# A change to a kernel

A Trainium2 kernel in raw Bass. Each change is traced through the code before it is run; then its result is given, and at the end why.

## The inputs

From the reference program:

~~~python
kernel_name = 'mk_prb_d1_jaxref_r8_612c96'
~~~

The reference program's inputs, by name, type and shape:

~~~text
L0_attn_x: float32 [16, 512, 128]
L0_attn_W_B: float32 [128, 128]
L0_attn_b_B: float32 [128]
L0_attn_W_C: float32 [128, 128]
L0_attn_b_C: float32 [128]
L0_attn_W_dt1: float32 [128, 32]
L0_attn_b_dt1: float32 [32]
L0_attn_W_dt2: float32 [32, 128]
L0_attn_b_dt2: float32 [128]
L0_attn_omega_base: float32 [128]
L0_attn_D: float32 [128]
L0_attn_W_out: float32 [128, 128]
L0_attn_b_out: float32 [128]
L0_ffn_W1: float32 [8, 128, 512]
L0_ffn_b1: float32 [8, 512]
L0_ffn_W2: float32 [8, 512, 128]
L0_ffn_b2: float32 [8, 128]
L0_ffn_Wg: float32 [128, 8]
L0_ffn_bg: float32 [8]
~~~

## The kernel

This version passes the check below. Parts that the changes do not touch are left out, as marked.

~~~python
from contextlib import ExitStack
import concourse.bass as bass
from concourse import mybir
ALU = mybir.AluOpType
ACT = mybir.ActivationFunctionType
F32 = mybir.dt.float32
F16 = mybir.dt.float16
BF16 = mybir.dt.bfloat16
I32 = mybir.dt.int32
U32 = mybir.dt.uint32
AX = mybir.AxisListType.X
RMAX = bass.bass_isa.ReduceOp.max
P = 128
B, SEQ, D = 16, 512, 128
TOK = B * SEQ
TPB = SEQ // P
T = B * TPB
E, FF, K = 8, 512, 2
CH = FF // P
RANK = 32
TILE = 512
GROUPS = TILE // P
N_TILES = K * TOK // TILE + E - 1
ROWS = N_TILES * TILE
ROW = D + 1
NOWHERE = 65535
ROUND = 1.5 * 2.0 ** 23
TWO_PI = 6.283185
U = 4
def need(eng, sem, count):
    if isinstance(count, int) and count <= 0:
        return
    eng.wait_ge(sem, count)
def steps(eng, n, body, unroll=U, peel=1, between=None, done=0):
    for j in range(done, peel * unroll):
        body(j // unroll, j % unroll)
    if between:
        between()
    with eng.Fori(peel, n // unroll) as k:
        for q in range(unroll):
            body(k, q)
    for j in range(n // unroll * unroll, n):
        body(j // unroll, j % unroll)
def program(nc, x, W_B, b_B, W_C, b_C, W_dt1, b_dt1, W_dt2, b_dt2, omega, D_skip, W_out, b_out,
            W1, b1, W2, b2, Wg, bg, out):
    with ExitStack() as ctx:
        def sb(name, shape, dt=F32):
            return ctx.enter_context(nc.sbuf_tensor(name, shape, dt))
        def sem(name):
            return ctx.enter_context(nc.semaphore(name))
        grouped = nc.dram_tensor("grouped", (ROWS, ROW), F32, kind="Internal").ap()
        expert_out = nc.dram_tensor("expert_out", (K * TOK, D), F32, kind="Internal").ap()
# ... lines 53 to 55 left out
        ps = ctx.enter_context(nc.psum_tensor("ps", [P, 8, 512], F32))
        acc = sb("acc", [P, T, D])
        row = sb("row", [P, T, ROW])
# ... lines 59 to 64 left out
        ident = sb("ident", [P, P])
        before = sb("before", [P, P], BF16)
# ... lines 67 to 70 left out
        wG = sb("wG", [P, E])
        wdt1 = sb("wdt1", [P, RANK])
        wdt1T = sb("wdt1T", [RANK, P])
        wdt2 = sb("wdt2", [RANK, P])
        wdt = sb("wdt", [P, P])
        cols = sb("cols", [P, 8])
        bout = sb("bout", [P, D])
        skip = sb("skip", [P, D])
        bgate = sb("bgate", [P, E])
        b1rows = sb("b1rows", [E * CH, P])
        b1T = sb("b1T", [P, E * CH])
        b2diag = sb("b2diag", [P, TPB, D])
        pT = sb("pT", [P, U, P])
        pTs = sb("pTs", [P, P])
# ... lines 85 to 100 left out
        lg = sb("lg", [P, T, E])
        pr = sb("pr", [P, T, E])
        gw = sb("gw", [P, T, E])
        g1 = sb("g1", [P, T, E])
        g2 = sb("g2", [P, T, E])
        stats = g2[:].rearrange("p t e -> p (t e)")[:, 0:T * 6].rearrange("p (t c) -> p t c", c=6)
        mask16 = sb("mask16", [P, T, E], BF16)
        mx = sb("mx", [P, T])
        sm = sb("sm", [P, T])
        m12 = sb("m12", [P, K, T])
        gk = sb("gk", [P, K, T])
        den = sb("den", [P, T])
        den0 = sb("den0", [P, T])
# ... lines 114 to 117 left out
        skipped = [v[:].rearrange("p t e -> p (t e)").rearrange("p (j d) -> p j d", j=TPB) for v in (lg, pr, gw, g1)]
# ... lines 119 to 125 left out
        def flat(v):
            return v[:].rearrange("p a b -> p (a b)")
# ... lines 128 to 137 left out
        def cut(v, at, n, dt=F32):
            words = n * (2 if dt == F16 else 4) // 4
            w = v[:, at[0]:at[0] + words]
            at[0] += words
            return w.bitcast(dt) if dt != F32 else w
        spent, at, at_spent = row[:].rearrange("p t c -> p (t c)"), [0], [0]
# ... lines 144 to 156 left out
        consts_in, w_in, b2_in, pads_out = sem("consts_in"), sem("w_in"), sem("b2_in"), sem("pads_out")
        pool_const, dve_const = sem("pool_const"), sem("dve_const")
        pe_setup, dve_setup, act_setup = sem("pe_setup"), sem("dve_setup"), sem("act_setup")
        passed = sem("passed")
        stats_done, moment, var_done, rstd_done, xn_done = (sem(n) for n in (
            "stats_done", "moment", "var_done", "rstd_done", "xn_done"))
        turned, xnT2_done, xnT_done, logits_done = (sem(n) for n in (
            "turned", "xnT2_done", "xnT_done", "logits_done"))
        row_done, skip_done, bout_done, bias_done = (sem(n) for n in (
            "row_done", "skip_done", "bout_done", "bias_done"))
        gate, gate_max, gate_exp, gate_mask, ranked, p_ready, p_turned, pT_done, pos_ready, tile_ready = (
            sem(n) for n in ("gate", "gate_max", "gate_exp", "gate_mask", "ranked", "p_ready", "p_turned",
                             "pT_done", "pos_ready", "tile_ready"))
        dest_done, scattered = sem("dest_done"), [sem("scattered0"), sem("scattered1")]
        topsq_done = sem("topsq_done")
        sumsq_done, maxsq_done, scales_done, scale_step, b1max_done = (sem(n) for n in (
# ... lines 173 to 188 left out
        N_CONSTS = 15
        LOADS = 4
        SPL = B // LOADS
        @block.sync
        def _(sp):
            def load_x(i):
                sp.dma_start(acc[:, i * SPL * TPB:(i + 1) * SPL * TPB, :].rearrange("p (b j) d -> p b j d", j=TPB),
                             x_seq[:, i * SPL:(i + 1) * SPL]).then_inc(x_in[i], 16)
# ... lines 197 to 208 left out
            sp.dma_start(grouped.rearrange("(p r) c -> p r c", p=P),
                         padrow[:, None, :].to_broadcast([P, ROWS // P, ROW])).then_inc(pads_out, 16)
            sp.wait_ge(scattered[0], 16 * T)
            sp.wait_ge(scattered[1], 16 * T)
            sp.wait_ge(pads_out, 16)
            def load(k, q):
                j = k * U + q
                need(sp, goes_done, j - U + 1)
                need(sp, xt_done, j - U + 1)
                sp.dma_start(xs[q], grouped[bass.ds(j * TILE, TILE), :].rearrange("(h p) c -> p h c", p=P)
                             ).then_inc(xs_in[q], 16)
# ... lines 220 to 228 left out
                             ).then_inc(back_in[b % (B // 2)], 16)
        @block.gpsimd
        def _(pool):
            nc.gpsimd.memset(ident[:], 0.0)
            nc.gpsimd.memset(ones16[:], 1.0)
            nc.gpsimd.memset(zeros[:], 0.0)
            nc.gpsimd.memset(minus_half[:], -0.5)
            nc.gpsimd.memset(padrow[:], 0.0)
            nc.gpsimd.iota(desc[:], pattern=[[-1, E]], base=E, channel_multiplier=0,
                           allow_small_or_imprecise_dtypes=True)
            nc.gpsimd.iota(jrow[:], pattern=[[1, N_TILES]], base=0, channel_multiplier=0,
                           allow_small_or_imprecise_dtypes=True)
            nc.gpsimd.memset(b2diag[:], 0.0).then_inc(pool_const, 1)
            pool.wait_ge(pool_const, 1)
            nc.gpsimd.affine_select(out=ident[:], in_=ident[:], compare_op=ALU.not_equal, fill=1.0, base=0,
                                    pattern=[[-1, P]], channel_multiplier=1)
            nc.gpsimd.affine_select(out=before[:], in_=ones16[:], compare_op=ALU.is_gt, fill=0.0, base=0,
                                    pattern=[[1, P]], channel_multiplier=-1)
            nc.gpsimd.iota(padrow[:, D:ROW].bitcast(I32), pattern=[[0, 1]], base=NOWHERE,
                           channel_multiplier=0).then_inc(pool_const, 1)
            pool.wait_ge(pool_const, 2)
            def first(k, q):
                t = bass.ds(k * U * TPB, U * TPB)
                pool.wait_ge(var_done, k + 1)
                nc.gpsimd.tensor_tensor(rstd[:, t], vare[:, t], minus_half[:], ALU.pow).then_inc(rstd_done, 1)
            def add_bias(k, q):
                b = k * U + q
                ts = bass.ds(b * TPB, TPB)
                pool.wait_ge(xn_done, TPB * (b + 1))
                pool.sem_inc(passed, 1)
                nc.gpsimd.tensor_tensor(acc[:, ts, :], acc[:, ts, :], bout[:, None, :].to_broadcast([P, TPB, D]),
                                        ALU.add).then_inc(bout_done, 1)
                pool.wait_ge(bout_done, b + 1)
                pool.wait_ge(skip_done, b + 1)
                pool.sem_inc(passed, 1)
                nc.gpsimd.tensor_tensor(acc[:, ts, :], acc[:, ts, :], skipped[q], ALU.add).then_inc(bias_done, 1)
            first(0, 0)
            first(1, 0)
            pool.wait_ge(consts_in, 16 * N_CONSTS)
            add_bias(0, 0)
            add_bias(0, 1)
            first(2, 0)
            add_bias(0, 2)
            add_bias(0, 3)
            first(3, 0)
            steps(pool, B, add_bias, done=U)
            pool.wait_ge(topsq_done, 1)
            nc.gpsimd.partition_all_reduce(maxsq[:], topsq[:], P, RMAX).then_inc(maxsq_done, 1)
            pool.wait_ge(b1max_done, 1)
            nc.gpsimd.partition_all_reduce(b1max[:], b1m[:], P, RMAX).then_inc(maxsq_done, 1)
            for w, (hi, lo) in enumerate(((w1h, w1l), (w2h, w2l))):
                pool.wait_ge(w_high, w + 1)
                nc.gpsimd.tensor_tensor(lo[:], wst[:, w, :], hi[:], ALU.subtract).then_inc(w_low, 1)
            for c in range(K):
                if c:
                    pool.wait_ge(scattered[0], 16 * T)
                nc.gpsimd.iota(row[:, :, D].bitcast(I32).rearrange("p (b j) -> p b j", j=TPB),
                               pattern=[[SEQ, B], [1, TPB]], base=c * TOK, channel_multiplier=TPB
                               ).then_inc(dest_done, 1)
                pool.wait_ge(dest_done, c + 1)
                if c == 0:
                    pool.wait_ge(pads_out, 16)
                    pool.wait_ge(pos_ready, 1)
                for t in range(T):
                    nc.gpsimd.indirect_dma_start(
                        grouped, bass.IndirectOffsetOnAxis(ap=pos[:, c, t:t + 1].bitcast(U32), axis=0),
                        row[:, t, :], None,
                        bounds_check=ROWS - 1, oob_is_err=False).then_inc(scattered[c], 16)
            def scatter(k, q):
                j, u = k * U + q, q % 2
                pool.wait_ge(y_done, j + 1)
                pool.wait_ge(goes_done, j + 1)
                pool.sem_inc(passed, 1)
                for h in range(GROUPS):
                    nc.gpsimd.indirect_dma_start(
                        expert_out, bass.IndirectOffsetOnAxis(ap=goes[:, q, h:h + 1].bitcast(U32), axis=0),
                        ysb[u][:, h, :], None, bounds_check=K * TOK - 1, oob_is_err=False).then_inc(y_out[u], 16)
            steps(pool, N_TILES, scatter)
        @block.tensor
        def _(pe):
            pe.wait_ge(consts_in, 16 * N_CONSTS)
            pe.wait_ge(pool_const, 2)
            nc.tensor.transpose(ps[0:RANK, 0, 0:P], wdt1[:], ident[:])
            nc.tensor.transpose(ps[:, 1, 0:E * CH], b1rows[:], ident[0:E * CH, 0:E * CH]).then_inc(pe_setup, 1)
            pe.wait_ge(act_setup, 1)
            nc.tensor.matmul(ps[:, 2, 0:P], wdt1T[:], wdt2[:], start=True, stop=True)
            nc.tensor.matmul(ps[:, 3, 0:1], wdt2[:], cols[0:RANK, 2:3], start=True, stop=True).then_inc(pe_setup, 1)
            pe.wait_ge(act_setup, 4)
            def logits(k, q):
                b, u = k * U + q, q % 2
                pe.wait_ge(xnT2_done, b + 1)
                for j in range(TPB):
                    mm = nc.tensor.matmul(ps[:, 2, bass.ds((b * TPB + j) * E, E)], xnT2[:, u, j:SEQ:TPB], wG[:],
                                          start=True, stop=True, skip_group_check=True)
                mm.then_inc(logits_done, 1)
            def turn(k, q):
                b, u = k * U + q, q % 2
                need(pe, xnT_done, b - 1)
                pe.wait_ge(xn_done, TPB * (b + 1))
                for j in range(TPB):
                    mm = nc.tensor.transpose(ps[:, u, j * P:(j + 1) * P], xn2[:, u, j, :], ident[:])
                mm.then_inc(turned, 1)
                if isinstance(k, int) and k == 0 and q == 0:
                    return
                logits(*((k, q - 1) if q else (k - 1, U - 1)))
            steps(pe, B, turn)
            logits(B // U - 1, U - 1)
            pe.wait_ge(gate_mask, 1)
            nc.tensor.matmul(ps[:, 3, :], before[:], mask16[:].rearrange("p t e -> p (t e)"), start=True, stop=True)
            nc.tensor.matmul(ps[:, 4, :], ones16[:], mask16[:].rearrange("p t e -> p (t e)"), start=True, stop=True
                             ).then_inc(ranked, 1)
            pe.wait_ge(p_ready, 1)
            for g in range(U):
                mm = nc.tensor.transpose(ps[:, 5, g * P:(g + 1) * P],
                                         gw[:, g * 16:(g + 1) * 16, :].rearrange("p t e -> p (t e)"), ident[:])
            mm.then_inc(p_turned, 1)
            def z(k, q):
                b, u = k * U + q, q % 2
                need(pe, relz_done, b - 1)
                need(pe, absz_done, b - 1)
                nc.tensor.matmul(ps[:, u, :], wdt[:], xnT[:, bass.ds(b, 1), :].rearrange("p a s -> p (a s)"),
                                 start=True, stop=True).then_inc(z_done, 1)
            pe.wait_ge(xnT_done, B)
            steps(pe, B, z)
            pe.wait_ge(b2_in, 16 * (T // U))
            pe.wait_ge(bias_done, B)
            pe.wait_ge(pos_ready, 1)
            def project(k, q):
                b, u = k * U + q, q % 2
                need(pe, acc_done, b - 1)
                if q == 0:
                    pe.wait_ge(pTs_done, k + 1)
                bank = ps[:, 6 + u, :]
                rows = slice(q * TPB * E, (q + 1) * TPB * E)
                nc.tensor.matmul(bank, pTs[rows, :], b2diag[rows].rearrange("p j d -> p (j d)"),
                                 start=True, stop=False, skip_group_check=True)
                nc.tensor.matmul(bank, ident[:], acc[:, bass.ds(b * TPB, TPB), :].rearrange("p j d -> p (j d)"),
                                 start=False, stop=False, skip_group_check=True)
                pe.wait_ge(ret_done, b + 1)
                for j in range(TPB):
                    mm = nc.tensor.matmul(ps[:, 6 + u, j * D:(j + 1) * D], ret[:, u, j:SEQ:TPB], wO[:],
                                          start=False, stop=(j == TPB - 1), skip_group_check=True)
                mm.then_inc(out_done, 1)
            def write_read(k, q):
                b, u = k * U + q, q % 2
                need(pe, content_done, b - 1)
                need(pe, ret_done, b - 1)
                xb = xnT[:, bass.ds(b, 1), :].rearrange("p a s -> p (a s)")
                nc.tensor.matmul(ps[:, 2 + u, :], wB[:], xb, start=True, stop=True)
                nc.tensor.matmul(ps[:, 4 + u, :], wC[:], xb, start=True, stop=True).then_inc(bc_done, 1)
                if isinstance(k, int) and k == 0 and q == 0:
                    return
                project(*((k, q - 1) if q else (k - 1, U - 1)))
            steps(pe, B, write_read)
            def turn_tile(k, q):
                j, u = k * U + q, q % 2
                pe.wait_ge(xs_in[q], 16 * (k + 1))
                for h in range(GROUPS):
                    mm = nc.tensor.transpose(ps[:, u, h * P:(h + 1) * P], xs[q][:, h, 0:D], ident[:])
                mm.then_inc(xt_done, 1)
            def weights_of(k, q):
                return pe.value_load(tile_column[0:1, bass.ds(k * U + q, 1)], min_val=0, max_val=(E - 1) * FF)
            def layer1(k, q, w0):
                j, u = k * U + q, q % 2
                pe.wait_ge(xl_done, j + 1)
                need(pe, gelu_done, CH * j)
                for c in range(CH):
                    o = ps[:, 2 + c, :]
                    hi, lo = (w[:, bass.ds(w0 + c * P, P)] for w in (w1h, w1l))
                    nc.tensor.matmul(o, hi, xh[q], start=True, stop=False)
                    nc.tensor.matmul(o, hi, xl[q], start=False, stop=False)
                    nc.tensor.matmul(o, lo, xh[q], start=False, stop=True).then_inc(l1_done, 1)
            def layer2(k, q, w0):
                j, u = k * U + q, q % 2
                pe.wait_ge(hl_done, CH * (j + 1))
                for h in range(GROUPS):
                    o = ps[:, 6 + u, h * D:(h + 1) * D]
                    for c in range(CH):
                        hi, lo = (w[:, bass.ds(w0 + c * D, D)] for w in (w2h, w2l))
                        a, b = (v[u][:, c, h * P:(h + 1) * P] for v in (hh, hl))
                        nc.tensor.matmul(o, a, hi, start=(c == 0), stop=False, skip_group_check=True)
                        nc.tensor.matmul(o, a, lo, start=False, stop=False, skip_group_check=True)
                        mm = nc.tensor.matmul(o, b, hi, start=False, stop=(c == CH - 1), skip_group_check=True)
                mm.then_inc(l2_done, 1)
            column = [None, None]
            def tile_step(k, q):
# ... lines 415 to 420 left out
                next_column = None if last else weights_of(k, q + 1)
                if not (isinstance(k, int) and k * U + q + 2 >= N_TILES):
                    turn_tile(*((k, q + 2) if q + 2 < U else (k + 1, q + 2 - U)))
                if not (isinstance(k, int) and k == 0 and q == 0):
                    layer2(*((k, q - 1) if q else (k - 1, U - 1)), column[0])
                column[:] = column[1], next_column
            turn_tile(0, 0)
            turn_tile(0, 1)
            project(B // U - 1, U - 1)
            pe.wait_ge(w_low, 2)
            pe.wait_ge(w_high, 2)
            pe.wait_ge(tile_ready, 1)
            steps(pe, N_TILES, tile_step)
            layer2((N_TILES - 1) // U, (N_TILES - 1) % U, column[0])
        @block.scalar
        def _(act):
            def col(i, v, n=P):
                act.dma_start(cols[0:n, i:i + 1], v.rearrange("(a b) -> a b", b=1)).then_inc(consts_in, 16)
            for i, v, n in ((0, b_B, P), (1, b_C, P), (2, b_dt1, RANK), (3, b_dt2, P), (4, omega, P)):
                col(i, v, n)
            for dst, src in ((wB, W_B), (wC, W_C), (wO, W_out), (wG, Wg), (wdt1, W_dt1), (wdt2, W_dt2)):
                act.dma_start(dst[:], src).then_inc(consts_in, 16)
            act.dma_start(b1rows[:], b1.rearrange("e (c f) -> (e c) f", f=P)).then_inc(consts_in, 16)
            act.dma_start(bout[:], b_out.partition_broadcast(P)).then_inc(consts_in, 16)
            act.dma_start(skip[:], D_skip.partition_broadcast(P)).then_inc(consts_in, 16)
            act.dma_start(bgate[:], bg.partition_broadcast(P)).then_inc(consts_in, 16)
            act.wait_ge(pe_setup, 1)
            nc.scalar.copy(wdt1T[:], ps[0:RANK, 0, 0:P]).then_inc(act_setup, 1)
            nc.scalar.copy(b1T[:], ps[:, 1, 0:E * CH]).then_inc(act_setup, 1)
            act.wait_ge(pe_setup, 2)
            nc.scalar.copy(wdt[:], ps[:, 2, 0:P]).then_inc(act_setup, 1)
            nc.scalar.activation(cols[:, 5:6], ps[:, 3, 0:1], ACT.Identity, bias=cols[:, 3:4]).then_inc(act_setup, 1)
            def keep(k, q):
                b, u = k * U + q, q % 2
                act.wait_ge(turned, b + 1)
                need(act, logits_done, b - 1)
                nc.scalar.copy(row[:, bass.ds(b * TPB, TPB), 0:D], xn2[:, u]).then_inc(row_done, 1)
                t = ps[:, u, :].rearrange("p (j n) -> p n j", j=TPB)
                nc.scalar.copy(xnT2[:, u, :].rearrange("p (n j) -> p n j", j=TPB), t).then_inc(xnT2_done, 1)
                nc.scalar.copy(xnT[:, bass.ds(b, 1), :].rearrange("p a (n j) -> p (a n) j", j=TPB), t
                               ).then_inc(xnT_done, 1)
                if not (isinstance(k, int) and k == 0):
                    square(b - U)
            def square(piece):
                nc.scalar.activation(squares[:, bass.ds(piece, 1), :].rearrange("p a n -> p (a n)"),
                                     shared[:, bass.ds(piece * SEQ, SEQ)], ACT.Square,
                                     accum_out=sumsq[:, bass.ds(piece, 1)]).then_inc(sumsq_done, 1)
            def weights_in():
                act.wait_ge(w_in, 32)
            steps(act, B, keep, between=weights_in)
            for piece in range(B - U, B):
                square(piece)
            act.wait_ge(gate_max, 1)
            nc.scalar.activation(pr[:], lg[:], ACT.Exp).then_inc(gate_exp, 1)
            act.wait_ge(scales_done, 1)
            act.wait_ge(sumsq_done, B)
            for w, hi in enumerate((w1h, w2h)):
                nc.scalar.activation(wst[:, w, :], wst[:, w, :], ACT.Copy, scale=scl[:, w:w + 1]).then_inc(w_scaled, 1)
                act.wait_ge(w_scaled, w + 1)
                nc.scalar.copy(hi[:], wst[:, w, :]).then_inc(w_high, 1)
            act.wait_ge(p_turned, 1)
            nc.scalar.copy(pT[:].rearrange("p g n -> p (g n)"), ps[:, 5, :]).then_inc(pT_done, 1)
            nc.scalar.preload_act_table_set("natural_log_exp_and_others")
            act.wait_ge(tile_ready, 1)
            def softplus(k, q):
                b, u = k * U + q, q % 2
                act.wait_ge(z_done, b + 1)
                need(act, exp_done, b - 1)
                nc.scalar.activation(absz[:, u, :], ps[:, u, :], ACT.Abs, bias=cols[:, 5:6]).then_inc(absz_done, 1)
                need(act, sum_done, b - 1)
                nc.scalar.activation(relz[:, u, :], ps[:, u, :], ACT.Relu, bias=cols[:, 5:6]).then_inc(relz_done, 1)
                act.wait_ge(absz_done, b + 1)
                need(act, ln_done, b - 1)
                nc.scalar.activation(ex[:, u, :], absz[:, u, :], ACT.Exp, scale=-1.0).then_inc(exp_done, 1)
                act.wait_ge(exp_done, b + 1)
                nc.scalar.activation(lnz[:, u, :], ex[:, u, :], ACT.Ln, bias=1.0).then_inc(ln_done, 1)
            steps(act, B, softplus)
            nc.scalar.preload_act_table(ACT.Sin)
            def waves(k, q):
                b, u = k * U + q, q % 2
                act.wait_ge(phase_done, b + 1)
                need(act, q2_done, b - 1)
                need(act, q1_done, b - 1)
                f = phase[:, bass.ds(b, 1), :].rearrange("p a s -> p (a s)")
                nc.scalar.activation(sn[:, u, :], f, ACT.Sin, scale=TWO_PI).then_inc(sin_done, 1)
                nc.scalar.activation(ab[:, u, :], f, ACT.Abs).then_inc(ab_done, 1)
                act.wait_ge(ab_done, b + 1)
                nc.scalar.activation(cs[:, u, :], ab[:, u, :], ACT.Sin, scale=-TWO_PI, bias=cols[:, 7:8]
                                     ).then_inc(cos_done, 1)
                if q == 0:
                    need(act, out_done, b)
                    nc.scalar.copy(pTs[:], pT[:, bass.ds(k, 1), :].rearrange("p a n -> p (a n)")).then_inc(pTs_done, 1)
                if not (isinstance(k, int) and k == 0 and q == 0):
                    keep_out(*((k, q - 1) if q else (k - 1, U - 1)))
            def keep_out(k, q):
                b, u = k * U + q, q % 2
                act.wait_ge(out_done, b + 1)
                nc.scalar.copy(acc[:, bass.ds(b * TPB, TPB), :].rearrange("p j d -> p (j d)"), ps[:, 6 + u, :]
                               ).then_inc(acc_done, 1)
            act.wait_ge(phase_done, B)
            act.wait_ge(ln_done, B)
            act.wait_ge(pT_done, 1)
            steps(act, B, waves)
            nc.scalar.preload_act_table(ACT.Gelu)
# ... lines 525 to 527 left out
            def high(k, q):
                j, u = k * U + q, q % 2
                act.wait_ge(xt_done, j + 1)
                need(act, l1_done, CH * (j - 3))
                nc.scalar.copy(xh[q], ps[:, u, 0:TILE]).then_inc(xh_done, 1)
            def gelu(k, q):
                j, u = k * U + q, q % 2
                e = act.value_load(tile_expert[0:1, bass.ds(j, 1)], min_val=0, max_val=E - 1)
                need(act, hl_done, CH * (j - 1))
                for c in range(CH):
                    act.wait_ge(l1_done, CH * j + c + 1)
                    nc.scalar.activation(gel[u][:, c, :], ps[:, 2 + c, :],
                                         ACT.Gelu, bias=b1T[:, bass.ds(e * CH + c, 1)], scale=scl[:, 2:3]
                                         ).then_inc(gelu_done, 1)
            def result(k, q):
                j, u = k * U + q, q % 2
                act.wait_ge(l2_done, j + 1)
                need(act, y_out[u], 16 * GROUPS * (2 * k + q // 2))
                nc.scalar.activation(ysb[u].rearrange("p h d -> p (h d)"), ps[:, 6 + u, 0:GROUPS * D], ACT.Copy,
                                     scale=scl[:, 4:5]).then_inc(y_done, 1)
            def tile_step(k, q):
                gelu(k, q)
                if not (isinstance(k, int) and k * U + q + 2 >= N_TILES):
                    high(*((k, q + 2) if q + 2 < U else (k + 1, q + 2 - U)))
                if not (isinstance(k, int) and k == 0 and q == 0):
                    result(*((k, q - 1) if q else (k - 1, U - 1)))
            act.wait_ge(tile_ready, 1)
            high(0, 0)
            high(0, 1)
            keep_out(B // U - 1, U - 1)
            steps(act, N_TILES, tile_step)
            result((N_TILES - 1) // U, (N_TILES - 1) % U)
            for b in range(B):
                act.wait_ge(add1_done, b + 1)
                act.dma_start(out_seq[:, b], acc[:, b * TPB:(b + 1) * TPB, :]).then_inc(stored, 16)
            act.wait_ge(stored, 16 * B)
        @block.vector
        def _(dve):
            def norm(k, q):
# ... lines 567 to 570 left out
                dve.wait_ge(rstd_done, k + 1)
                for j in range(TPB):
                    t = b * TPB + j
                    nc.vector.tensor_scalar(xn2[:, u, j, :], acc[:, bass.ds(t, 1), :].rearrange("p a d -> p (a d)"),
                                            mean[:, bass.ds(t, 1)], rstd[:, bass.ds(t, 1)], ALU.subtract, ALU.mult
                                            ).then_inc(xn_done, 1)
                need(dve, bias_done, b - U + 1)
                dve.wait_ge(xn_done, TPB * (b + 1))
                nc.vector.tensor_tensor(skipped[q], xn2[:, u], skip[:, None, :].to_broadcast([P, TPB, D]), ALU.mult
                                        ).then_inc(skip_done, 1)
            def moments(k, _):
                dve.wait_ge(x_in[k], 16)
                for i in range(U * TPB):
                    t = k * U * TPB + i
                    mm = nc.vector.bn_stats(stats[:, bass.ds(t, 1), :].rearrange("p a c -> p (a c)"),
                                            acc[:, bass.ds(t, 1), :].rearrange("p a d -> p (a d)"))
                mm.then_inc(stats_done, 1)
                dve.wait_ge(stats_done, k + 1)
                ts = bass.ds(k * U * TPB, U * TPB)
                m_even, s_even, m_odd, s_odd = (stats[:, ts, i:i + 1].rearrange("p t a -> p (t a)") for i in (1, 2, 4, 5))
                nc.vector.tensor_tensor(mean[:, ts], m_even, m_odd, ALU.add)
                nc.vector.tensor_tensor(gap[:, ts], m_even, m_odd, ALU.subtract)
                nc.vector.tensor_tensor(vare[:, ts], s_even, s_odd, ALU.add).then_inc(moment, 1)
                dve.wait_ge(moment, 2 * k + 1)
                nc.vector.tensor_scalar(mean[:, ts], mean[:, ts], 0.5, None, ALU.mult)
# ... lines 596 to 598 left out
                dve.wait_ge(moment, 2 * k + 2)
                nc.vector.tensor_tensor(vare[:, ts], vare[:, ts], gap[:, ts], ALU.add).then_inc(var_done, 1)
            moments(0, 0)
            moments(1, 0)
            dve.wait_ge(consts_in, 16 * N_CONSTS)
            norm(0, 0)
            norm(0, 1)
# ... lines 606 to 610 left out
            V = nc.vector
            n_gate = [0]
            def link(ins):
                n_gate[0] += 1
                ins.then_inc(gate, 1)
                dve.wait_ge(gate, n_gate[0])
            def over_e(v):
                return v[:, :, None].to_broadcast([P, T, E])
            dve.wait_ge(act_setup, 4)
            V.tensor_reduce(b1m[:], b1T[:], AX, ALU.max, apply_absolute_value=True).then_inc(b1max_done, 1)
            dve.wait_ge(sumsq_done, B)
            V.tensor_reduce(topsq[:], sumsq[:].rearrange("p (w n) -> p w n", w=2), AX, ALU.max).then_inc(topsq_done, 1)
            dve.wait_ge(logits_done, B)
            dve.wait_ge(bias_done, B)
            dve.wait_ge(pool_const, 2)
            dve.wait_ge(consts_in, 16 * N_CONSTS)
            link(V.memset(cols[:, 7:8], 1.5707963))
            link(V.tensor_scalar(cols[:, 6:7], cols[:, 4:5], 1.0 / 6.283185307179586, None, ALU.mult))
            link(V.tensor_tensor(lg[:], ps[:, 2, :].rearrange("p (t e) -> p t e", e=E),
                                 bgate[:, None, :].to_broadcast([P, T, E]), ALU.add))
            link(V.tensor_reduce(mx[:], lg[:], AX, ALU.max))
            V.tensor_tensor(lg[:], lg[:], over_e(mx[:]), ALU.subtract).then_inc(gate_max, 1)
            n_scale = [0]
            def scale(ins):
                n_scale[0] += 1
                ins.then_inc(scale_step, 1)
                dve.wait_ge(scale_step, n_scale[0])
# ... lines 638 to 657 left out
            for c, one_hot in ((0, g1), (1, g2)):
# ... lines 659 to 663 left out
                if c == 0:
                    rest = lg
                    link(V.scalar_tensor_tensor(out=lg[:].rearrange("p t e -> p (t e)"),
                                                in0=g1[:].rearrange("p t e -> p (t e)"), scalar=-2.0,
                                                in1=pr[:].rearrange("p t e -> p (t e)"), op0=ALU.mult, op1=ALU.add))
            V.tensor_tensor(mask16[:], g1[:], g2[:], ALU.add).then_inc(gate_mask, 1)
            dve.wait_ge(gate_mask, 1)
            link(V.tensor_tensor(den[:], m12[:, 0, :], m12[:, 1, :], ALU.add))
            link(V.tensor_scalar(den0[:], den[:], 0.0, None, ALU.is_equal))
            link(V.tensor_tensor(den[:], den[:], den0[:], ALU.add))
            link(V.reciprocal(den[:], den[:]))
            link(V.tensor_tensor(gk[:, 0, :], m12[:, 0, :], den[:], ALU.mult))
            link(V.tensor_tensor(gk[:, 1, :], m12[:, 1, :], den[:], ALU.mult))
            link(V.tensor_tensor(pr[:], pr[:], mask16[:], ALU.mult))
            V.tensor_tensor(gw[:], pr[:], over_e(den[:]), ALU.mult).then_inc(p_ready, 1)
            dve.wait_ge(p_ready, 1)
            dve.wait_ge(ranked, 1)
            dve.wait_ge(row_done, B)
            dve.wait_ge(turned, B)
            link(V.tensor_copy(tot, ps[:, 4, :].rearrange("p (t e) -> p e t", e=E)))
            for e in range(E):
                i = V.tensor_tensor_scan(cum[:, e, :], tot[:, e, :], zeros[:, 0:T], 0.0, ALU.add, ALU.add)
# ... lines 686 to 701 left out
            V.tensor_copy(pos[:], posf[:]).then_inc(pos_ready, 1)
            link(V.tensor_tensor(past, jrow[:, :, None].to_broadcast([P, N_TILES, E]),
                                 ends[:, None, :].to_broadcast([P, N_TILES, E]), ALU.is_ge))
            link(V.tensor_reduce(tile_e[:], past, AX, ALU.add))
            V.tensor_scalar(tile_expert[:], tile_e[:], float(E - 1), None, ALU.min)
            V.tensor_scalar(tile_column[:], tile_e[:], float(E - 1), float(FF), ALU.min, ALU.mult).then_inc(tile_ready, 1)
            w_turn = cols[:, 6:7]
            def total(k, q):
                b, u = k * U + q, q % 2
                dve.wait_ge(ln_done, b + 1)
                dve.wait_ge(relz_done, b + 1)
                need(dve, phase_done, b - 1)
                V.tensor_tensor_scan(steps_sum[u], relz[:, u, :], lnz[:, u, :], 0.0, ALU.add, ALU.add
                                     ).then_inc(sum_done, 1)
            def to_phase(k, q):
                b, u = k * U + q, q % 2
                dve.wait_ge(sum_done, b + 1)
                need(dve, t2, b)
                V.tensor_scalar(turns, steps_sum[u], w_turn, ROUND, ALU.mult, ALU.add).then_inc(t1, 1)
                if not (isinstance(k, int) and k * U + q + 1 == B):
                    total(*((k, q + 1) if q + 1 < U else (k + 1, 0)))
                dve.wait_ge(t1, b + 1)
                need(dve, phase_done, b)
                V.tensor_scalar(whole, turns, ROUND, None, ALU.subtract).then_inc(t2, 1)
                dve.wait_ge(t2, b + 1)
                V.scalar_tensor_tensor(out=phase[:, bass.ds(b, 1), :].rearrange("p a s -> p (a s)"),
                                       in0=steps_sum[u], scalar=w_turn, in1=whole, op0=ALU.mult, op1=ALU.subtract
                                       ).then_inc(phase_done, 1)
            dve.wait_ge(p_turned, 1)
            dve.wait_ge(w_low, 2)
            total(0, 0)
            for j in range(U):
                to_phase(0, j)
            with dve.Fori(1, B // U - 1) as k:
                for q in range(U):
# ... lines 737 to 739 left out
            def write(k, q):
                b, u = k * U + q, q % 2
                xb = xnT[:, bass.ds(b, 1), :].rearrange("p a s -> p (a s)")
                dve.wait_ge(bc_done, b + 1)
                V.scalar_tensor_tensor(out=content, in0=ps[:, 2 + u, :], scalar=cols[:, 0:1], in1=xb,
                                       op0=ALU.add, op1=ALU.mult).then_inc(content_done, 1)
            def recall(k, q):
                b, u = k * U + q, q % 2
                dve.wait_ge(content_done, b + 1)
                dve.wait_ge(cos_done, b + 1)
                V.tensor_tensor(p1, content, cs[:, u, :], ALU.mult).then_inc(p1_done, 1)
                V.tensor_tensor(p2, content, sn[:, u, :], ALU.mult).then_inc(p2_done, 1)
                dve.wait_ge(p1_done, b + 1)
                need(dve, ret_done, b)
                V.tensor_tensor_scan(m1, p1, zeros[:], 0.0, ALU.add, ALU.add).then_inc(m1_done, 1)
                dve.wait_ge(p2_done, b + 1)
                V.tensor_tensor_scan(m2, p2, zeros[:], 0.0, ALU.add, ALU.add).then_inc(m2_done, 1)
                dve.wait_ge(m1_done, b + 1)
                V.tensor_tensor(q1, m1, cs[:, u, :], ALU.mult).then_inc(q1_done, 1)
                dve.wait_ge(m2_done, b + 1)
                V.tensor_tensor(q2, m2, sn[:, u, :], ALU.mult).then_inc(q2_done, 1)
                if not (isinstance(k, int) and k * U + q + 1 == B):
                    write(*((k, q + 1) if q + 1 < U else (k + 1, 0)))
                dve.wait_ge(q2_done, b + 1)
                dve.wait_ge(q1_done, b + 1)
                V.tensor_tensor(qs, q1, q2, ALU.add).then_inc(qs_done, 1)
                dve.wait_ge(qs_done, b + 1)
                need(dve, out_done, b - 1)
                V.scalar_tensor_tensor(out=ret[:, u, :], in0=ps[:, 4 + u, :], scalar=cols[:, 1:2], in1=qs,
                                       op0=ALU.add, op1=ALU.mult).then_inc(ret_done, 1)
            dve.wait_ge(phase_done, B)
            write(0, 0)
            for j in range(U):
                recall(0, j)
            with dve.Fori(1, B // U - 1) as k:
                for q in range(U):
                    recall(k, q)
            for j in range(U):
                recall(B // U - 1, j)
            def low(k, q):
                j, u = k * U + q, q % 2
                dve.wait_ge(xh_done, j + 1)
                need(dve, l1_done, CH * (j - 3))
                V.tensor_tensor(xl[q], ps[:, u, 0:TILE], xh[q], ALU.subtract).then_inc(xl_done, 1)
            def keep_goes(k, q):
                dve.wait_ge(xs_in[q], 16 * (k + 1))
                need(dve, y_out[q % 2], 16 * GROUPS * (2 * k + q // 2 - 1))
                V.tensor_copy(goes[:, q, :], xs[q][:, :, D].bitcast(I32)).then_inc(goes_done, 1)
            def hidden(k, q):
                j, u = k * U + q, q % 2
                need(dve, l2_done, j - 1)
                for c in range(CH):
                    dve.wait_ge(gelu_done, CH * j + c + 1)
                    g, a, b = (v[u][:, c, :] for v in (gel, hh, hl))
                    V.tensor_scalar(a, g, scl[:, 3:4], None, ALU.mult).then_inc(hh_done, 1)
                    dve.wait_ge(hh_done, CH * j + c + 1)
                    V.scalar_tensor_tensor(out=b, in0=g, scalar=scl[:, 3:4], in1=a, op0=ALU.mult, op1=ALU.subtract
                                           ).then_inc(hl_done, 1)
            def tile_step(k, q):
                if not (isinstance(k, int) and k * U + q + 1 >= N_TILES):
                    keep_goes(*((k, q + 1) if q + 1 < U else (k + 1, 0)))
                hidden(k, q)
                if not (isinstance(k, int) and k * U + q + 2 >= N_TILES):
                    low(*((k, q + 2) if q + 2 < U else (k + 1, q + 2 - U)))
# ... lines 804 to 820 left out
_INS = ["x", "W_B", "b_B", "W_C", "b_C", "W_dt1", "b_dt1", "W_dt2", "b_dt2", "omega_base", "D", "W_out", "b_out"]
_FFN = ["W1", "b1", "W2", "b2", "Wg", "bg"]
def kernel(**inputs):
# ... lines 824 to 829 left out
    for name in ["L0_attn_" + n for n in _INS] + ["L0_ffn_" + n for n in _FFN]:
# ... lines 831 to 834 left out
        args.append(nc.dram_tensor("in_" + name, a.shape, _mybir.dt.from_np(a.dtype), kind="ExternalInput").ap())
    out = nc.dram_tensor("out_0", (TOK, D), F32, kind="ExternalOutput").ap()
# ... lines 837 to 840 left out
~~~

## The check

Each version is built for the chip and then run in the instruction-level simulator with its race detector on. The run must end, and the outputs must be finite and agree with the reference within bounds. A version can fail by a data race, a semaphore race, a deadlock, NaN or inf, wrong values, a read of memory that it has not written, or a refusal by the build. The simulator fills memory that was never written with NaN and refuses most reads of bytes that still belong to an earlier tile.

## Change 1, to the kernel above

~~~diff
--- before.py
+++ after.py
@@ -74,7 +74,8 @@
         wdt2 = sb("wdt2", [RANK, P])
         wdt = sb("wdt", [P, P])
         cols = sb("cols", [P, 8])
-        bout = sb("bout", [P, D])
+        bout = sb("bout", [1, D])
+        ones_row = sb("ones_row", [1, P])
         skip = sb("skip", [P, D])
         bgate = sb("bgate", [P, E])
         b1rows = sb("b1rows", [E * CH, P])
@@ -104,6 +105,7 @@
         g1 = sb("g1", [P, T, E])
         g2 = sb("g2", [P, T, E])
         stats = g2[:].rearrange("p t e -> p (t e)")[:, 0:T * 6].rearrange("p (t c) -> p t c", c=6)
+        gates = g2
         mask16 = sb("mask16", [P, T, E], BF16)
         mx = sb("mx", [P, T])
         sm = sb("sm", [P, T])
@@ -162,8 +164,7 @@
             "stats_done", "moment", "var_done", "rstd_done", "xn_done"))
         turned, xnT2_done, xnT_done, logits_done = (sem(n) for n in (
             "turned", "xnT2_done", "xnT_done", "logits_done"))
-        row_done, skip_done, bout_done, bias_done = (sem(n) for n in (
-            "row_done", "skip_done", "bout_done", "bias_done"))
+        row_done, skip_done, skipped_added = (sem(n) for n in ("row_done", "skip_done", "skipped_added"))
         gate, gate_max, gate_exp, gate_mask, ranked, p_ready, p_turned, pT_done, pos_ready, tile_ready = (
             sem(n) for n in ("gate", "gate_max", "gate_exp", "gate_mask", "ranked", "p_ready", "p_turned",
                              "pT_done", "pos_ready", "tile_ready"))
@@ -232,6 +233,7 @@
             nc.gpsimd.memset(ident[:], 0.0)
             nc.gpsimd.memset(ones16[:], 1.0)
             nc.gpsimd.memset(zeros[:], 0.0)
+            nc.gpsimd.memset(ones_row[:], 1.0)
             nc.gpsimd.memset(minus_half[:], -0.5)
             nc.gpsimd.memset(padrow[:], 0.0)
             nc.gpsimd.iota(desc[:], pattern=[[-1, E]], base=E, channel_multiplier=0,
@@ -251,27 +253,21 @@
                 t = bass.ds(k * U * TPB, U * TPB)
                 pool.wait_ge(var_done, k + 1)
                 nc.gpsimd.tensor_tensor(rstd[:, t], vare[:, t], minus_half[:], ALU.pow).then_inc(rstd_done, 1)
-            def add_bias(k, q):
+            def add_skipped(k, q):
                 b = k * U + q
                 ts = bass.ds(b * TPB, TPB)
-                pool.wait_ge(xn_done, TPB * (b + 1))
-                pool.sem_inc(passed, 1)
-                nc.gpsimd.tensor_tensor(acc[:, ts, :], acc[:, ts, :], bout[:, None, :].to_broadcast([P, TPB, D]),
-                                        ALU.add).then_inc(bout_done, 1)
-                pool.wait_ge(bout_done, b + 1)
                 pool.wait_ge(skip_done, b + 1)
                 pool.sem_inc(passed, 1)
-                nc.gpsimd.tensor_tensor(acc[:, ts, :], acc[:, ts, :], skipped[q], ALU.add).then_inc(bias_done, 1)
+                nc.gpsimd.tensor_tensor(acc[:, ts, :], acc[:, ts, :], skipped[q], ALU.add).then_inc(skipped_added, 1)
             first(0, 0)
             first(1, 0)
-            pool.wait_ge(consts_in, 16 * N_CONSTS)
-            add_bias(0, 0)
-            add_bias(0, 1)
+            add_skipped(0, 0)
+            add_skipped(0, 1)
             first(2, 0)
-            add_bias(0, 2)
-            add_bias(0, 3)
+            add_skipped(0, 2)
+            add_skipped(0, 3)
             first(3, 0)
-            steps(pool, B, add_bias, done=U)
+            steps(pool, B, add_skipped, done=U)
             pool.wait_ge(topsq_done, 1)
             nc.gpsimd.partition_all_reduce(maxsq[:], topsq[:], P, RMAX).then_inc(maxsq_done, 1)
             pool.wait_ge(b1max_done, 1)
@@ -337,11 +333,6 @@
             nc.tensor.matmul(ps[:, 3, :], before[:], mask16[:].rearrange("p t e -> p (t e)"), start=True, stop=True)
             nc.tensor.matmul(ps[:, 4, :], ones16[:], mask16[:].rearrange("p t e -> p (t e)"), start=True, stop=True
                              ).then_inc(ranked, 1)
-            pe.wait_ge(p_ready, 1)
-            for g in range(U):
-                mm = nc.tensor.transpose(ps[:, 5, g * P:(g + 1) * P],
-                                         gw[:, g * 16:(g + 1) * 16, :].rearrange("p t e -> p (t e)"), ident[:])
-            mm.then_inc(p_turned, 1)
             def z(k, q):
                 b, u = k * U + q, q % 2
                 need(pe, relz_done, b - 1)
@@ -350,8 +341,14 @@
                                  start=True, stop=True).then_inc(z_done, 1)
             pe.wait_ge(xnT_done, B)
             steps(pe, B, z)
+            pe.wait_ge(p_ready, 1)
+            for g in range(U):
+                mm = nc.tensor.transpose(ps[:, 5, g * P:(g + 1) * P],
+                                         gates[:, g * 16:(g + 1) * 16, :].rearrange("p t e -> p (t e)"), ident[:])
+            mm.then_inc(p_turned, 1)
+            pe.wait_ge(pT_done, 1)
             pe.wait_ge(b2_in, 16 * (T // U))
-            pe.wait_ge(bias_done, B)
+            pe.wait_ge(skipped_added, B)
             pe.wait_ge(pos_ready, 1)
             def project(k, q):
                 b, u = k * U + q, q % 2
@@ -362,6 +359,8 @@
                 rows = slice(q * TPB * E, (q + 1) * TPB * E)
                 nc.tensor.matmul(bank, pTs[rows, :], b2diag[rows].rearrange("p j d -> p (j d)"),
                                  start=True, stop=False, skip_group_check=True)
+                nc.tensor.matmul(bank, ones_row[:], bout[:, None, :].to_broadcast([1, TPB, D]),
+                                 start=False, stop=False, skip_group_check=True)
                 nc.tensor.matmul(bank, ident[:], acc[:, bass.ds(b * TPB, TPB), :].rearrange("p j d -> p (j d)"),
                                  start=False, stop=False, skip_group_check=True)
                 pe.wait_ge(ret_done, b + 1)
@@ -424,9 +423,9 @@
                 if not (isinstance(k, int) and k == 0 and q == 0):
                     layer2(*((k, q - 1) if q else (k - 1, U - 1)), column[0])
                 column[:] = column[1], next_column
+            project(B // U - 1, U - 1)
             turn_tile(0, 0)
             turn_tile(0, 1)
-            project(B // U - 1, U - 1)
             pe.wait_ge(w_low, 2)
             pe.wait_ge(w_high, 2)
             pe.wait_ge(tile_ready, 1)
@@ -441,7 +440,7 @@
             for dst, src in ((wB, W_B), (wC, W_C), (wO, W_out), (wG, Wg), (wdt1, W_dt1), (wdt2, W_dt2)):
                 act.dma_start(dst[:], src).then_inc(consts_in, 16)
             act.dma_start(b1rows[:], b1.rearrange("e (c f) -> (e c) f", f=P)).then_inc(consts_in, 16)
-            act.dma_start(bout[:], b_out.partition_broadcast(P)).then_inc(consts_in, 16)
+            act.dma_start(bout[:], b_out.rearrange("(a b) -> a b", a=1)).then_inc(consts_in, 16)
             act.dma_start(skip[:], D_skip.partition_broadcast(P)).then_inc(consts_in, 16)
             act.dma_start(bgate[:], bg.partition_broadcast(P)).then_inc(consts_in, 16)
             act.wait_ge(pe_setup, 1)
@@ -460,7 +459,9 @@
                 nc.scalar.copy(xnT[:, bass.ds(b, 1), :].rearrange("p a (n j) -> p (a n) j", j=TPB), t
                                ).then_inc(xnT_done, 1)
                 if not (isinstance(k, int) and k == 0):
-                    square(b - U)
+                    square((k - 1) * (U + 1) + q)
+                    if q == U - 1:
+                        square((k - 1) * (U + 1) + U)
             def square(piece):
                 nc.scalar.activation(squares[:, bass.ds(piece, 1), :].rearrange("p a n -> p (a n)"),
                                      shared[:, bass.ds(piece * SEQ, SEQ)], ACT.Square,
@@ -468,8 +469,7 @@
             def weights_in():
                 act.wait_ge(w_in, 32)
             steps(act, B, keep, between=weights_in)
-            for piece in range(B - U, B):
-                square(piece)
+            square(B - 1)
             act.wait_ge(gate_max, 1)
             nc.scalar.activation(pr[:], lg[:], ACT.Exp).then_inc(gate_exp, 1)
             act.wait_ge(scales_done, 1)
@@ -478,8 +478,6 @@
                 nc.scalar.activation(wst[:, w, :], wst[:, w, :], ACT.Copy, scale=scl[:, w:w + 1]).then_inc(w_scaled, 1)
                 act.wait_ge(w_scaled, w + 1)
                 nc.scalar.copy(hi[:], wst[:, w, :]).then_inc(w_high, 1)
-            act.wait_ge(p_turned, 1)
-            nc.scalar.copy(pT[:].rearrange("p g n -> p (g n)"), ps[:, 5, :]).then_inc(pT_done, 1)
             nc.scalar.preload_act_table_set("natural_log_exp_and_others")
             act.wait_ge(tile_ready, 1)
             def softplus(k, q):
@@ -495,6 +493,8 @@
                 act.wait_ge(exp_done, b + 1)
                 nc.scalar.activation(lnz[:, u, :], ex[:, u, :], ACT.Ln, bias=1.0).then_inc(ln_done, 1)
             steps(act, B, softplus)
+            act.wait_ge(p_turned, 1)
+            nc.scalar.copy(pT[:].rearrange("p g n -> p (g n)"), ps[:, 5, :]).then_inc(pT_done, 1)
             nc.scalar.preload_act_table(ACT.Sin)
             def waves(k, q):
                 b, u = k * U + q, q % 2
@@ -552,9 +552,9 @@
                 if not (isinstance(k, int) and k == 0 and q == 0):
                     result(*((k, q - 1) if q else (k - 1, U - 1)))
             act.wait_ge(tile_ready, 1)
+            keep_out(B // U - 1, U - 1)
             high(0, 0)
             high(0, 1)
-            keep_out(B // U - 1, U - 1)
             steps(act, N_TILES, tile_step)
             result((N_TILES - 1) // U, (N_TILES - 1) % U)
             for b in range(B):
@@ -574,7 +574,7 @@
                     nc.vector.tensor_scalar(xn2[:, u, j, :], acc[:, bass.ds(t, 1), :].rearrange("p a d -> p (a d)"),
                                             mean[:, bass.ds(t, 1)], rstd[:, bass.ds(t, 1)], ALU.subtract, ALU.mult
                                             ).then_inc(xn_done, 1)
-                need(dve, bias_done, b - U + 1)
+                need(dve, skipped_added, b - U + 1)
                 dve.wait_ge(xn_done, TPB * (b + 1))
                 nc.vector.tensor_tensor(skipped[q], xn2[:, u], skip[:, None, :].to_broadcast([P, TPB, D]), ALU.mult
                                         ).then_inc(skip_done, 1)
@@ -621,7 +621,7 @@
             dve.wait_ge(sumsq_done, B)
             V.tensor_reduce(topsq[:], sumsq[:].rearrange("p (w n) -> p w n", w=2), AX, ALU.max).then_inc(topsq_done, 1)
             dve.wait_ge(logits_done, B)
-            dve.wait_ge(bias_done, B)
+            dve.wait_ge(skipped_added, B)
             dve.wait_ge(pool_const, 2)
             dve.wait_ge(consts_in, 16 * N_CONSTS)
             link(V.memset(cols[:, 7:8], 1.5707963))
@@ -668,15 +668,6 @@
                                                 in1=pr[:].rearrange("p t e -> p (t e)"), op0=ALU.mult, op1=ALU.add))
             V.tensor_tensor(mask16[:], g1[:], g2[:], ALU.add).then_inc(gate_mask, 1)
             dve.wait_ge(gate_mask, 1)
-            link(V.tensor_tensor(den[:], m12[:, 0, :], m12[:, 1, :], ALU.add))
-            link(V.tensor_scalar(den0[:], den[:], 0.0, None, ALU.is_equal))
-            link(V.tensor_tensor(den[:], den[:], den0[:], ALU.add))
-            link(V.reciprocal(den[:], den[:]))
-            link(V.tensor_tensor(gk[:, 0, :], m12[:, 0, :], den[:], ALU.mult))
-            link(V.tensor_tensor(gk[:, 1, :], m12[:, 1, :], den[:], ALU.mult))
-            link(V.tensor_tensor(pr[:], pr[:], mask16[:], ALU.mult))
-            V.tensor_tensor(gw[:], pr[:], over_e(den[:]), ALU.mult).then_inc(p_ready, 1)
-            dve.wait_ge(p_ready, 1)
             dve.wait_ge(ranked, 1)
             dve.wait_ge(row_done, B)
             dve.wait_ge(turned, B)
@@ -705,6 +696,14 @@
             link(V.tensor_reduce(tile_e[:], past, AX, ALU.add))
             V.tensor_scalar(tile_expert[:], tile_e[:], float(E - 1), None, ALU.min)
             V.tensor_scalar(tile_column[:], tile_e[:], float(E - 1), float(FF), ALU.min, ALU.mult).then_inc(tile_ready, 1)
+            link(V.tensor_tensor(den[:], m12[:, 0, :], m12[:, 1, :], ALU.add))
+            link(V.tensor_scalar(den0[:], den[:], 0.0, None, ALU.is_equal))
+            link(V.tensor_tensor(den[:], den[:], den0[:], ALU.add))
+            link(V.reciprocal(den[:], den[:]))
+            link(V.tensor_tensor(gk[:, 0, :], m12[:, 0, :], den[:], ALU.mult))
+            link(V.tensor_tensor(gk[:, 1, :], m12[:, 1, :], den[:], ALU.mult))
+            link(V.tensor_tensor(pr[:], pr[:], mask16[:], ALU.mult))
+            V.tensor_tensor(gates[:], pr[:], over_e(den[:]), ALU.mult).then_inc(p_ready, 1)
             w_turn = cols[:, 6:7]
             def total(k, q):
                 b, u = k * U + q, q % 2
@@ -727,7 +726,7 @@
                 V.scalar_tensor_tensor(out=phase[:, bass.ds(b, 1), :].rearrange("p a s -> p (a s)"),
                                        in0=steps_sum[u], scalar=w_turn, in1=whole, op0=ALU.mult, op1=ALU.subtract
                                        ).then_inc(phase_done, 1)
-            dve.wait_ge(p_turned, 1)
+            dve.wait_ge(p_ready, 1)
             dve.wait_ge(w_low, 2)
             total(0, 0)
             for j in range(U):
@@ -768,6 +767,7 @@
                 V.scalar_tensor_tensor(out=ret[:, u, :], in0=ps[:, 4 + u, :], scalar=cols[:, 1:2], in1=qs,
                                        op0=ALU.add, op1=ALU.mult).then_inc(ret_done, 1)
             dve.wait_ge(phase_done, B)
+            dve.wait_ge(p_turned, 1)
             write(0, 0)
             for j in range(U):
                 recall(0, j)
~~~

### Trace

1. The hunks in order.
 - `bout` shrinks from [P, D] to [1, D], and `ones_row` [1, P] is new.
 - `gates = g2` names the buffer that also holds `stats`.
 - `bout_done` and `bias_done` go; `skipped_added` comes.
 - Pool: `memset(ones_row[:], 1.0)`; `add_bias` becomes `add_skipped`, losing the `xn_done` wait, the bias add, the `consts_in` wait and one `passed` increment.
 - PE: the four gate transposes (bank 5) move after the `z` loop and read `gates`; a `pT_done` wait follows; `project` gains a K=1 matmul into bank 6+u; `project(3, 3)` moves before `turn_tile`.
 - ACT: `bout` DMA, `square` indices, the pT copy after softplus, `keep_out(3, 3)` before `high`.
 - DVE: renamed waits; the `den`..`gates` block moves after `tile_ready`; `p_ready` is waited for before `total`, and `p_turned` before `write`.

2. `bout` and `ones_row`. The load views `b_out` as [1, 128] and still adds 16 to `consts_in`. Five cols, six weights, b1rows, bout, skip and bgate make 15, equal to `N_CONSTS`. PE opens with `pe.wait_ge(consts_in, 16 * N_CONSTS)`, so the bytes have landed. The `ones_row` memset precedes the counted Pool instructions. Each Pool core works in order on its own partitions, partition 0 belongs to one core, and the later `iota` that raises `pool_const` to 2 runs on that core also. PE waits for 2.

3. Is the new matmul legal? `ones_row[:]` is a [1, 128] stationary, `bout[:, None, :].to_broadcast([1, TPB, D])` a moving operand of 4 x 128 = 512 columns on the same partition, and the output is one 2 KiB bank. Both inputs are SBUF fp32. A repeated source step of 0 lies in the free dimension. The other `project` operands are flattened to 2-D and this is 3-D; the element count agrees, though a shape check of the builder is not visible here.

4. Accumulation in bank 6+u. The pTs matmul has `start=True` over all 512 columns and 128 partitions. The bias, ident and four `wO` matmuls have `start=False`, so each adds, as the Trainium skill's PSUM page says of set bits. Four j slices of 128 columns each get acc, gate bias, b_out and ret. `b_out` is added once per token, since the Pool add is gone. Nothing printed reads `acc` for the bias between the Pool step and `project`.

5. `add_skipped`. Pool overwrites `acc` for block b, which DVE reads in norm. DVE runs `dve.wait_ge(xn_done, TPB * (b + 1))` before the multiply that increments `skip_done`, and Pool waits for `skip_done` b+1, so the removed wait is covered. For block 0: xn_done 4, skip_done 1, add; block 15: 64, 16. Reuse of `skipped[q]`: b=4 needs `skipped_added` 2 - 1 = 1 by b - U + 1 = 1, the add of block 0. `skip` arrives before `norm(0, 0)`, because DVE waits for `consts_in`. Four norms of norm's first lines are left out and are not judged. `passed` has no printed waiter.

6. Squares. For k=1, q=0..3 the pieces are 0, 1, 2, 3 and 4; k=2 gives 5 to 9; k=3 gives 10 to 14; the tail gives 15. All sixteen `sumsq` columns are written once, and `sumsq_done` reaches 16. `weights_in` runs before the Fori, so `shared` is loaded. The offset at k=3 ends at 15 x 512 = 7680, in range. What `squares` overlays is left out.

7. The moved DVE chain. Links count up in Python order, so `gate` stays in step. `den`, `m12`, `pr` and `mask16` are read after `pos` is made. Could lines 686 to 701 use `pr` or `m12` as scratch? They are left out; the printed `tot` and `cum` sit behind `row_done` and `turned`, which points away from these buffers, and no printed line writes `pr` there. `g2` was read for `mask16` and the positions earlier on the same engine, with `link` waits in between, so the write to `gates` follows those reads.

8. Who overwrites `g2` before the transposes? PE now reads it only after z(15), by which time DVE has run `total` and every `to_phase`. Those write `steps_sum`, `turns`, `whole` and `phase`, whose definitions are left out. The `p_turned` wait stands before `write(0, 0)`, whose `content` is the next scratch. `gw` needs no guard any longer since no transpose reads it. DVE itself finishes with `pr` and `g2` at `p_ready` before `total`.

9. Could softplus hurt the moved chain? ACT starts at `tile_ready`, now before `den`. It writes `absz`, `relz`, `ex` and `lnz`, each indexed [:, u, :] over 2 x 512 columns; `pr` and its like have 512 words per buffer. Their placement is not printed.

10. Is there a cycle? PE z(b) needs `relz_done` and `absz_done`; ACT needs `sum_done`; DVE `total` needs its own `p_ready` and `w_low`, both available without PE transposes. After z(15) PE waits for `p_ready`, already given. ACT leaves softplus(15), waits for `p_turned`, copies, gives `pT_done`; PE goes on. DVE finishes `phase_done` 16, then meets `p_turned`. The loop does not close.

11. Bank 5. The transposes write it; ACT reads it; PE waits for `pT_done` before `write_read`, whose u=1 writes bank 5. Banks 3 and 4 were read by DVE before `pos_ready`, which PE awaits before `write_read`. Banks 0 and 1, reused by `turn_tile`, were last read by softplus, which precedes the pT copy on strict-FIFO ACT.

12. The tail. PE `project(3, 3)` needs `ret_done` 16, `acc_done` 14 and `pTs_done` 4; waves(15) has issued keep_out(14), giving `acc_done` 15. ACT `keep_out(3, 3)` waits for `out_done` 16, then `high(0, 0)` waits for `xt_done` 1 from the following `turn_tile`. Both queues swapped alike, so neither waits on a later item of the other.

13. Forecast. No printed line yields a fault. The riskiest access is PE's late read of `gates`; the `p_ready` wait orders its write, and DVE's `p_turned` wait before `write(0, 0)` holds off the later scratch. What remains is hidden aliasing and the builder's view of the 3-D broadcast operand. A pass is expected.

Verdict before the run: it passes the check (chance of passing: 72 in 100).

### Result

The version failed with a data race.

~~~text
PsumBankConflict: PSUM bank conflict (core 0): PE WRITE(ps) and the earlier PE WRITE(ps) both use PSUM bank 7, partitions 0-31, and nothing orders them: the earlier instruction is PE instruction #168 and engine PE is only synchronized with PE instructions through #158. PSUM collision: two Tensor Engine matmuls from different row tiles (stationary operands at SBUF partitions 32 and 0, tiling mode 32x128) write the same PSUM bank quadrant (partitions 0-127 and 0-127) without ordering. The PE array runs different row tiles of one tiling mode concurrently; on trn2 this is NRT error 1004 (PSUM_COLLISION) at 4 or more fp32 columns per matmul and silently wrong sums at 1-2 columns.
Prior Instruction I-1237 :  PE Matmult out=[dt.float32@ps_set+3584:[[4096, 128], [1, 512]]] in=[dt.float32@b2diag_set+16384:[[512, 32], [1, 512]], dt.float32@pTs_set+4096:[[128, 32], [1, 128]]] start_tensor_calc=True stop_tensor_calc=False tile_size=(32, 128) tile_position=(32, 0) 
Current Instruction I-1238 :  PE Matmult out=[dt.float32@ps_set+3584:[[4096, 128], [1, 512]]] in=[dt.float32@bout_set:[[128, 1], [0, 4], [1, 128]], dt.float32@ones_row_set:[[128, 1], [1, 128]]] start_tensor_calc=False stop_tensor_calc=False tile_size=(32, 128) tile_position=(0, 0) 
~~~

## Trying a fix

The message pairs two TensorE writes to bank 7: I-1237, the pTs matmul of `project(0, 1)`, with stationary rows 32 to 63 because `rows` starts at q * TPB * E = 32, and I-1238, the added `ones_row` matmul, with its only row at partition 0. Both run in mode 32x128, at tile positions (32, 0) and (0, 0), so queue order does not separate them. At q = 0 the positions agree; q = 1, 2 and 3 differ. The added line, with its one-partition operands, set this off. A repair can put the bias matmul on the pTs row tile. Copies of both operands on partitions 32q allow that without a semaphore. Moving the matmul behind `ident` would rest on an intervening mode change to order the pair.

~~~diff
--- before.py
+++ after.py
@@ -75,6 +75,6 @@
         wdt = sb("wdt", [P, P])
         cols = sb("cols", [P, 8])
-        bout = sb("bout", [1, D])
-        ones_row = sb("ones_row", [1, P])
+        bout = sb("bout", [P, D])
+        ones_row = sb("ones_row", [P, P])
         skip = sb("skip", [P, D])
         bgate = sb("bgate", [P, E])
@@ -360,5 +360,6 @@
                 nc.tensor.matmul(bank, pTs[rows, :], b2diag[rows].rearrange("p j d -> p (j d)"),
                                  start=True, stop=False, skip_group_check=True)
-                nc.tensor.matmul(bank, ones_row[:], bout[:, None, :].to_broadcast([1, TPB, D]),
+                lead = slice(q * TPB * E, q * TPB * E + 1)
+                nc.tensor.matmul(bank, ones_row[lead, :], bout[lead, None, :].to_broadcast([1, TPB, D]),
                                  start=False, stop=False, skip_group_check=True)
                 nc.tensor.matmul(bank, ident[:], acc[:, bass.ds(b * TPB, TPB), :].rearrange("p j d -> p (j d)"),
@@ -441,5 +442,5 @@
                 act.dma_start(dst[:], src).then_inc(consts_in, 16)
             act.dma_start(b1rows[:], b1.rearrange("e (c f) -> (e c) f", f=P)).then_inc(consts_in, 16)
-            act.dma_start(bout[:], b_out.rearrange("(a b) -> a b", a=1)).then_inc(consts_in, 16)
+            act.dma_start(bout[:], b_out.partition_broadcast(P)).then_inc(consts_in, 16)
             act.dma_start(skip[:], D_skip.partition_broadcast(P)).then_inc(consts_in, 16)
             act.dma_start(bgate[:], bg.partition_broadcast(P)).then_inc(consts_in, 16)
~~~

The bias matmul now starts at partition 0, 32, 64 or 96, the same as its pTs partner, so both use one row tile and queue order suffices. Reuse of a bank by a later block still waits for `acc_done`. Each partition row costs what it did, since one-partition tensors reserve all partitions; `consts_in` stays at 15 loads. The memset still precedes `pool_const`. Left-out aliases and the builder's handling of a sliced one-row operand remain the risk. Chance of passing: 87 in 100.

The patched version passed the check.

The pass confirms that a bias matmul on the row tile of its `pTs` partner clears the report; the patched version was not run on a chip. This cures the fault: the pair shares one row tile, with no wait added. It gives up the one-partition `bout` and `ones_row` and the one-row load of `b_out`. The alternative behind `ident` was not tried.

## Why change 1 failed

The rule stands in the Trainium skill's PSUM page: two TensorE writes from different row tiles of one tiling mode may not access one bank at the same time, and software has to order them. Before the change, `pTs` was followed directly by `ident[:]`, whose 128 rows use a different tiling mode. How a chip treats a 32-row matmul followed by a full one was not run.

The trace in hindsight. Step 4 went wrong and step 3 stopped short. Step 3 asked only whether "`ones_row[:]` is a [1, 128] stationary" was legal, and step 4 counted that "each adds" in bank 6+u. Neither step asked which rows of the array each matmul occupies, although the printed `rows` slice moves with q and `ones_row` does not. With the PSUM page's rule on row tiles, that was enough to predict the collision.

Step 13's "No printed line yields a fault" was therefore false, and it named the late read of `gates` as the riskiest access, which no run blames. The patched version keeps that read and passed.

Step 8 also said too much with "by which time DVE has run `total` and every `to_phase`": z(15) waits only for `relz_done` and `absz_done` 14, and the Relu of block 13 needs only `sum_done` 12, so later blocks may still be open on DVE. That slip did not cause the failure.

The counts of 15 constants, square pieces 0 to 15, and `acc_done` 14 against 15 recount correctly. The "2 - 1 = 1" in step 5 matches no printed expression, though its result, b - U + 1 = 1 for b=4, is right.

To carry over. When a matmul that does not use all 128 contraction rows is added beside others that write its PSUM bank, in one accumulation group or not, compare its stationary operand's start partition and row count with theirs: two different row tiles of one tiling mode must not write the same PSUM bank and quadrant unordered.
